# Retention scores for batches 1–7 moved to three split float32r matmuls, with high/low operand buffers, their producers on ScalarE and VectorE, and a new ordering semaphore

A Trainium2 kernel in raw Bass, reviewed for correctness before it was run.

## The reference

~~~python
import numpy as np
import jax
import jax.numpy as jnp
def _softmax(x, axis=-1):
    return jax.nn.softmax(x, axis=axis)
def _gelu(x):
    return jax.nn.gelu(x, approximate=True)
def _silu(x):
    return jax.nn.silu(x)
def _sigmoid(x):
    return jax.nn.sigmoid(x)
def _layernorm(x, axis=-1, eps=1e-05):
    m = jnp.mean(x, axis=axis, keepdims=True)
    v = jnp.var(x, axis=axis, keepdims=True)
    return (x - m) / jnp.sqrt(v + eps)
def _scatter_add(tgt, idx, src, axis=0):
    return tgt.at[idx].add(src)
def _segment_sum(src, seg, n):
    return jax.ops.segment_sum(src, seg, n)
kernel_name = 'mk_prb_d1_jaxref_r8_591e25'
def setup_inputs(seed: int=0):
    np.random.seed(seed)
    _w = jnp.asarray
    def _L0_attn_setup():
        import jax, jax.numpy as jnp
        import numpy as np
        EPS = 1e-05
        def xpos_rotate(x, offset=0, conjugate=False):
            b, s, h, dh = x.shape
            expoent = jnp.arange(0, dh, 2, dtype=jnp.float32) / dh
            angle = 10.0 ** (-4.0 * expoent)
            if conjugate:
                angle = -angle
            pos = jnp.arange(offset, s + offset, dtype=jnp.float32)
            nangle = pos[:, None] * angle[None, :]
            sin = jnp.sin(nangle)[None, :, None, :]
            cos = jnp.cos(nangle)[None, :, None, :]
            x0 = x[..., 0::2]
            x1 = x[..., 1::2]
            rot = jnp.stack([x0 * cos - x1 * sin, x0 * sin + x1 * cos], axis=-1)
            return rot.reshape(b, s, h, dh)
        def decay_mask(nseq, scale):
            idx = jnp.arange(nseq)
            diff = idx[:, None] - idx[None, :]
            mask = (diff >= 0).astype(scale.dtype)
            diff_c = jnp.maximum(diff, 0).astype(scale.dtype)
            logd = diff_c[None, :, :] * jnp.log(scale)[:, None, None]
            return jnp.exp(logd) * mask[None, :, :]
        def group_norm(R, gamma, beta, nheads):
            b, s, d = R.shape
            dh = d // nheads
            Rg = R.reshape(b, s, nheads, dh)
            mu = jnp.mean(Rg, axis=-1, keepdims=True)
            var = jnp.var(Rg, axis=-1, keepdims=True)
            Rn = (Rg - mu) * jax.lax.rsqrt(var + EPS)
            Rn = Rn * gamma.reshape(1, 1, nheads, dh) + beta.reshape(1, 1, nheads, dh)
            return Rn.reshape(b, s, d)
        key = jax.random.key(seed)
        ks = jax.random.split(key, 7)
        b, s, d, h = (2, 256, 128, 16)
        dh = d // h
        x = jax.random.normal(ks[0], (b, s, d), dtype=jnp.float32)
        std_qkv = float(np.sqrt(2.0 / (dh + d)))
        std_o = float(np.sqrt(2.0 / (d + d)))
        WQ = jax.random.normal(ks[1], (h, dh, d), dtype=jnp.float32) * std_qkv
        WK = jax.random.normal(ks[2], (h, dh, d), dtype=jnp.float32) * std_qkv
        WV = jax.random.normal(ks[3], (h, dh, d), dtype=jnp.float32) * std_qkv
        WO = jax.random.normal(ks[4], (d, d), dtype=jnp.float32) * std_o
        gamma = jnp.ones((d,), dtype=jnp.float32)
        beta = jnp.zeros((d,), dtype=jnp.float32)
        return {'x': x, 'WQ': WQ, 'WK': WK, 'WV': WV, 'WO': WO, 'gamma': gamma, 'beta': beta}
    _L0_attn_in = _L0_attn_setup()
    def _L0_ffn_setup():
        import jax, jax.numpy as jnp
        import numpy as np
        D_MODEL = 128
        D_HIDDEN = 512
        NUM_EXPERT = 8
        TOP_K = 2
        B, N = (1, 1024)
        def _expert_mlp(x, W1, b1, W2, b2, W3, b3):
            h = jax.nn.gelu(jnp.einsum('bnd,dh->bnh', x, W1) + b1, approximate=False)
            h = jax.nn.gelu(jnp.einsum('bnh,hk->bnk', h, W2) + b2, approximate=False)
            return jnp.einsum('bnh,hd->bnd', h, W3) + b3
        key = jax.random.key(seed)
        ks = jax.random.split(key, 8)
        s1 = 1.0 / np.sqrt(D_MODEL)
        s2 = 1.0 / np.sqrt(D_HIDDEN)
        return {'x': jax.random.normal(ks[0], (B, N, D_MODEL), jnp.float32), 'expert_tokens': jax.random.normal(ks[1], (NUM_EXPERT, D_MODEL), jnp.float32), 'W1': jax.random.normal(ks[2], (NUM_EXPERT, D_MODEL, D_HIDDEN), jnp.float32) * s1, 'b1': jnp.zeros((NUM_EXPERT, D_HIDDEN), jnp.float32), 'W2': jax.random.normal(ks[3], (NUM_EXPERT, D_HIDDEN, D_HIDDEN), jnp.float32) * s2, 'b2': jnp.zeros((NUM_EXPERT, D_HIDDEN), jnp.float32), 'W3': jax.random.normal(ks[4], (NUM_EXPERT, D_HIDDEN, D_MODEL), jnp.float32) * s2, 'b3': jnp.zeros((NUM_EXPERT, D_MODEL), jnp.float32)}
    _L0_ffn_in = _L0_ffn_setup()
    _d = {'L0_attn_x': _L0_attn_in['x'], 'L0_attn_WQ': _L0_attn_in['WQ'], 'L0_attn_WK': _L0_attn_in['WK'], 'L0_attn_WV': _L0_attn_in['WV'], 'L0_attn_WO': _L0_attn_in['WO'], 'L0_attn_gamma': _L0_attn_in['gamma'], 'L0_attn_beta': _L0_attn_in['beta'], 'L0_ffn_expert_tokens': _L0_ffn_in['expert_tokens'], 'L0_ffn_W1': _L0_ffn_in['W1'], 'L0_ffn_b1': _L0_ffn_in['b1'], 'L0_ffn_W2': _L0_ffn_in['W2'], 'L0_ffn_b2': _L0_ffn_in['b2'], 'L0_ffn_W3': _L0_ffn_in['W3'], 'L0_ffn_b3': _L0_ffn_in['b3']}
    _x0 = _d['L0_attn_x']
    _d['L0_attn_x'] = jax.random.normal(jax.random.fold_in(jax.random.key(seed), 1), (8, 256, 128), dtype=_x0.dtype)
    del _x0
    return _d
def reference(L0_attn_x, L0_attn_WQ, L0_attn_WK, L0_attn_WV, L0_attn_WO, L0_attn_gamma, L0_attn_beta, L0_ffn_expert_tokens, L0_ffn_W1, L0_ffn_b1, L0_ffn_W2, L0_ffn_b2, L0_ffn_W3, L0_ffn_b3):
    def _L0_attn_ref(x, WQ, WK, WV, WO, gamma, beta):
        import jax, jax.numpy as jnp
        import numpy as np
        EPS = 1e-05
        def xpos_rotate(x, offset=0, conjugate=False):
            b, s, h, dh = x.shape
            expoent = jnp.arange(0, dh, 2, dtype=jnp.float32) / dh
            angle = 10.0 ** (-4.0 * expoent)
            if conjugate:
                angle = -angle
            pos = jnp.arange(offset, s + offset, dtype=jnp.float32)
            nangle = pos[:, None] * angle[None, :]
            sin = jnp.sin(nangle)[None, :, None, :]
            cos = jnp.cos(nangle)[None, :, None, :]
            x0 = x[..., 0::2]
            x1 = x[..., 1::2]
            rot = jnp.stack([x0 * cos - x1 * sin, x0 * sin + x1 * cos], axis=-1)
            return rot.reshape(b, s, h, dh)
        def decay_mask(nseq, scale):
            idx = jnp.arange(nseq)
            diff = idx[:, None] - idx[None, :]
            mask = (diff >= 0).astype(scale.dtype)
            diff_c = jnp.maximum(diff, 0).astype(scale.dtype)
            logd = diff_c[None, :, :] * jnp.log(scale)[:, None, None]
            return jnp.exp(logd) * mask[None, :, :]
        def group_norm(R, gamma, beta, nheads):
            b, s, d = R.shape
            dh = d // nheads
            Rg = R.reshape(b, s, nheads, dh)
            mu = jnp.mean(Rg, axis=-1, keepdims=True)
            var = jnp.var(Rg, axis=-1, keepdims=True)
            Rn = (Rg - mu) * jax.lax.rsqrt(var + EPS)
            Rn = Rn * gamma.reshape(1, 1, nheads, dh) + beta.reshape(1, 1, nheads, dh)
            return Rn.reshape(b, s, d)
        b, s, d = x.shape
        h, dh, _ = WQ.shape
        Q = jnp.einsum('bsd,hud->bshu', x, WQ)
        K = jnp.einsum('bsd,hud->bshu', x, WK)
        V = jnp.einsum('bsd,hud->bshu', x, WV)
        Q = xpos_rotate(Q)
        K = xpos_rotate(K)
        QK = jnp.einsum('bihd,bjhd->bhij', Q, K)
        scale = 1.0 - 2.0 ** (-5.0 - jnp.arange(h, dtype=jnp.float32))
        D = decay_mask(s, scale)
        QKD = QK * D[None]
        R = jnp.einsum('bhij,bjhd->bihd', QKD, V)
        R = R.reshape(b, s, d)
        R = group_norm(R, gamma, beta, h)
        y = R @ WO
        return y
    def _L0_ffn_ref(x, expert_tokens, W1, b1, W2, b2, W3, b3):
        import jax, jax.numpy as jnp
        import numpy as np
        D_MODEL = 128
        D_HIDDEN = 512
        NUM_EXPERT = 8
        TOP_K = 2
        B, N = (1, 1024)
        def _expert_mlp(x, W1, b1, W2, b2, W3, b3):
            h = jax.nn.gelu(jnp.einsum('bnd,dh->bnh', x, W1) + b1, approximate=False)
            h = jax.nn.gelu(jnp.einsum('bnh,hk->bnk', h, W2) + b2, approximate=False)
            return jnp.einsum('bnh,hd->bnd', h, W3) + b3
        scores = jnp.einsum('bnd,ed->bne', x, expert_tokens)
        _, topk_idx = jax.lax.top_k(scores, TOP_K)
        outputs = jnp.zeros_like(x)
        num_expert = W1.shape[0]
        for i in range(num_expert):
            w = jnp.mean((topk_idx == i).astype(x.dtype), axis=-1, keepdims=True)
            y = _expert_mlp(x, W1[i], b1[i], W2[i], b2[i], W3[i], b3[i])
            outputs = outputs + y * w
        return outputs
    x = L0_attn_x
    xn = _layernorm(x, axis=-1)
    x = x + _L0_attn_ref(xn, L0_attn_WQ, L0_attn_WK, L0_attn_WV, L0_attn_WO, L0_attn_gamma, L0_attn_beta) + _L0_ffn_ref(xn, L0_ffn_expert_tokens, L0_ffn_W1, L0_ffn_b1, L0_ffn_W2, L0_ffn_b2, L0_ffn_W3, L0_ffn_b3)
    return x
_drawn_inputs = setup_inputs
def setup_inputs(seed=0):
    import zlib
    import numpy as np
    out = dict(_drawn_inputs(seed))
    spreads = {'L0_attn_gamma': (1.0, 0.2),
     'L0_attn_beta': (0.0, 0.1),
     'L0_ffn_b1': (0.0, 0.392),
     'L0_ffn_b2': (0.0, 0.1),
     'L0_ffn_b3': (0.0, 0.1)}
    factors = {}
    for name, (base, spread) in spreads.items():
        noise = np.random.default_rng([zlib.crc32(name.encode()), seed]).standard_normal(out[name].shape)
        drawn = base * np.exp(spread * noise) if base else spread * noise
        out[name] = jnp.asarray(drawn.astype(out[name].dtype))
    for name, factor in factors.items():
        out[name] = (out[name] * factor).astype(out[name].dtype)
    return out
~~~

## The kernel before

This version passed the check below.

Parts that the change does not touch are left out, as marked.

~~~python
import numpy as np
import concourse.bass as bass
from concourse import mybir
F32 = mybir.dt.float32
F32R = mybir.dt.float32r
BF16 = mybir.dt.bfloat16
F16 = mybir.dt.float16
I32 = mybir.dt.int32
U32 = mybir.dt.uint32
ALU = mybir.AluOpType
ACT = mybir.ActivationFunctionType
AX = mybir.AxisListType
NTOK, D, HID, NEXP = 2048, 128, 512, 8
NB, SEQ, NHEAD = 8, 256, 16
NPAIR, NONE = 16, 7
NT = 2 * NPAIR + NONE
NTP = 40
KINDS = "PPPPSPPSPPSPPSPPSPPPPSS"
NS = len(KINDS)
SLOTS, PLACE = [], []
for kind in KINDS:
    n, ones = len(PLACE), KINDS[:len(SLOTS)].count("S")
# ... lines 23 to 28 left out
W_N = 1160
STEPS = 4
RING = (0, 1, 2, 4, 5)
GN = 14
C_ID, C_MASK, C_BLK, C_CEN = 0, 128, 256, 384
C_TAB = 512
C_P = 1536
C_IT = 1537
C_K = 1577
C_L = 1593
C_SP = 1657
C_SR = 1658
C_W = 1659
C_T = 1667
C_B = 1683
C_CM = 1687
C_N = 1815
B_IO, B_TRI, B_ONE = 0, 128, 256
B_N = 384
W_Q, W_K, W_V, W_O, W_E, W_G = 0, 128, 256, 384, 512, 520
W_A = 522
# ... lines 50 to 83 left out
def moe_retention_kernel(nc, x, wts, wa, w2, cf, cb, out):
    def at(name, cols, dt, off, parts=128):
        return nc.alloc_sbuf_tensor_at(name, [parts, cols], dt, offset=off)
    room, place = [16512], {}
    def sb(name, cols, dt=F32):
        place[name] = room[0]
        t_ = at(name, cols, dt, room[0])
        room[0] += (cols * (2 if dt in (BF16, F16) else 4) + 31) // 32 * 32
        assert room[0] <= 229368, name
        return t_
    w2h = [sb(f"w2h{i}", 2048, F32R) for i in range(3)]
    w2l = [sb(f"w2l{i}", 2048, F32R) for i in range(3)]
    raw = [at(f"raw{i}", 2048, F32, place[f"w2l{i}"]) for i in range(3)]
    was = [sb(f"wa{i}", W_N) for i in range(5)]
    xg = [sb(f"xg{i}", 128) for i in range(8)]
    xs = [sb(f"xs{i}", 128) for i in range(2)]
    xfh, xfl = ([sb(f"xf{n}{i}", 256, F32R) for i in range(2)] for n in "hl")
    w1h, w1l = ([sb(f"w1{n}{i}", 512, F32R) for i in range(2)] for n in "hl")
    g1 = sb("g1", 1024)
    h1h = [sb(f"h1h{i}", 1024, F32R) for i in range(2)]
    h1l = [sb(f"h1l{i}", 1024, F32R) for i in range(2)]
    h2 = [sb(f"h2{i}", 1024) for i in range(2)]
    hs = [sb(f"hs{i}", 512) for i in range(2)]
    g2 = sb("g2", 512)
    ys = [sb(f"ys{i}", 128) for i in range(8)]
    ident = sb("ident", 128)
    gidx, sidx = sb("gidx", NTP, U32), sb("sidx", NTP, U32)
    exi = sb("exi", 1, I32)
    cs, tab, wt = sb("cs", 384), sb("tab", 1024), sb("wt", W_A)
    small, cbs = sb("small", C_CM - C_P), sb("cbs", B_N, F16)
    vsb = sb("vsb", 2048)
    qk, qs = sb("qk", 4096), sb("qs", 4096)
    qx = [sb(f"qx{i}", 1024) for i in range(2)]
    pt = [sb(f"pt{i}", 512) for i in range(4)]
    vm = [sb(f"vm{i}", 640) for i in range(2)]
    kt, smt, ec = sb("kt", 128), sb("smt", 128), sb("ec", 8)
    rt, sq, rn, ob = sb("rt", 256), sb("sq", 256), sb("rn", 256), sb("ob", 256)
    vr, hv, yn, tn = (sb(n, 32) for n in ("vr", "hv", "yn", "tn"))
    mv, st, rstd, nb, eps = sb("mv", 32), sb("st", 96), sb("rstd", 16), sb("nb", 16), sb("eps", 2)
    xn = at("xn", 2048, F32, place["w2l2"])
    cbf = at("cbf", B_N, F32, place["w2l1"])
    xrt = at("xrt", 2048, F32, place["w2h0"])
    cen = at("cen", 128, F32, place["w2h1"])
    xnt = at("xnt", 2048, F32, place["h1l0"])
    oh = [at(f"oh{i}", 1024, F16, place["h1h0"] + 2048 * i) for i in range(4)]
    bt = at("bt", 32 * NTP, F16, place["h20"])
    pio, tio = at("pio", 1024, F16, place["h21"]), at("tio", 16 * NTP, F16, place["h21"] + 2048)
    o = [place["h20"] + 2560]
    def scratch(name, cols, dt=F32):
        t_ = at(name, cols, dt, o[0])
        o[0] += (cols * (2 if dt in (BF16, F16) else 4) + 31) // 32 * 32
        return t_
    prod = scratch("prod", 256)
    past, sel = scratch("past", 16), scratch("sel", 1)
    assert o[0] <= place["g2"]
    o[0] = place["g1"]
    sc, s0, s1, eq, cm = (scratch(n, 128) for n in ("sc", "s0", "s1", "eq", "cm"))
    pick = scratch("pick", 256)
    assert o[0] <= place["h1h0"]
    o[0] = place["g2"]
    mx = scratch("mx", 16)
    msk = scratch("msk", 128, F16)
# ... lines 146 to 149 left out
    tbe = scratch("tbe", NTP)
    assert o[0] <= place["ys0"]
    ps = [nc.alloc_psum_tensor(f"ps{i}", [128, 512], F32) for i in range(8)]
    xnd = nc.dram_tensor("xnd", (NTOK, D), F32, kind="Internal").ap()
    cmask, cblk, ccen = (cs[:, 128 * i:128 * i + 128] for i in range(3))
    pcol = small[:, C_P - C_P:C_P - C_P + 1]
    iot = small[:, C_IT - C_P:C_IT - C_P + NTP]
    half_end = small[0:NS, C_SP - C_P:C_SP - C_P + 1]
    back_end = small[0:NS, C_SR - C_P:C_SR - C_P + 1]
    k128 = small[:, C_K - C_P:C_K - C_P + 16]
    lm8 = small[:, C_L - C_P:C_L - C_P + 64]
    tok = small[:, C_T - C_P:C_T - C_P + 16]
    wgt = small[:, C_W - C_P:C_W - C_P + 8]
    own = small[:, C_B - C_P:C_B - C_P + 4]
    b_io, b_tri, b_one = (cbs[:, 128 * i:128 * i + 128] for i in range(3))
    S = nc.alloc_semaphore
    V, A, G, T, P = nc.vector, nc.scalar, nc.gpsimd, nc.tensor, nc.sync
    r3 = lambda ap, a, b: ap.rearrange("p (a b) -> p a b", a=a, b=b)
    mm = lambda o_, l, r, s=True, p=True: T.matmul(o_, l, r, start=s, stop=p, skip_group_check=True)
    d_x, d_g, d_w2, d_wa, d_qs = ([S(f"d_{n}{i}") for i in range(k)] for n, k in
                            (("x", 4), ("g", 8), ("w2", 3), ("wa", 5), ("qs", 4)))
    d_small, d_id, d_we, d_cen, d_wt, d_tab, d_cs, d_cb, d_xn, d_out, d_s = (
        S(f"d_{n}") for n in ("small", "id", "we", "cen", "wt", "tab", "cs", "cb", "xn", "out", "s"))
    v_eps, v_ec, v_bn, v_mv, v_rs, v_nb, v_xn, v_cb, v_disp, v_bt, v_oh = (
        S(f"v_{n}") for n in ("eps", "ec", "bn", "mv", "rs", "nb", "xn", "cb", "disp", "bt", "oh"))
    v_t, v_rot, v_p, v_smt, v_gn, v_rn = (S(f"v_{n}") for n in ("t", "rot", "p", "smt", "gn", "rn"))
    v_h1l, v_w2l, v_ys, v_xl, v_w1l = (S(f"v_{n}") for n in ("h1l", "w2l", "ys", "xl", "w1l"))
    a_sd, a_xn, a_ev, a_qx, a_kt, a_vm, a_rt, a_sq, a_an, a_y = (
        S(f"a_{n}") for n in ("sd", "xn", "ev", "qx", "kt", "vm", "rt", "sq", "an", "y"))
    a_xf, a_g1, a_h1h, a_h2, a_w2h, a_w1h, a_b3 = (S(f"a_{n}") for n in ("xf", "g1", "h1h", "h2", "w2h", "w1h", "b3"))
    g_vz, g_exp = S("g_vz"), S("g_exp")
    t_ec, t_u, t_sc, t_cnt, t_tb = (S(f"t_{n}") for n in ("ec", "u", "sc", "cnt", "tb"))
    t_kt, t_s, t_qk, t_av, t_cross, t_cen, t_back, t_y = (
        S(f"t_{n}") for n in ("kt", "s", "qk", "av", "cross", "cen", "back", "y"))
    t_gT, t_l1, t_l2, t_l3 = (S(f"t_{n}") for n in ("gT", "l1", "l2", "l3"))
    mvv = mv[:].rearrange("p (t k) -> p t k", k=2)
    psd = ps[3][:, 256:392]
    xt = x.rearrange("(t p) d -> p t d", p=128)
    xv = xn[:].rearrange("p (t d) -> p t d", d=128)
    ov = out.rearrange("(b p c) d -> b p c d", p=128, c=2)
    first = lambda i: SLOTS[i][0]
    last = lambda i: SLOTS[i][-1]
    wid = lambda i: 128 * len(SLOTS[i])
    ones_to = [sum(len(ts) == 1 for ts in SLOTS[:i]) for i in range(NS)]
    split = lambda i: i > 0 and len(SLOTS[i]) == 2
    split_to = [sum(split(j) for j in range(i + 1)) for i in range(NS)]
    slot_of = {t: i for i, ts in enumerate(SLOTS) for t in ts}
    TWO = [i for i in range(NS) if len(SLOTS[i]) == 2 or i in (4, 7, 10, 13, 16)]
    steps_of = {i: [2 * TWO.index(i) + 1, 2 * TWO.index(i) + 2] if i in TWO else [] for i in range(NS)}
    parts = lambda i: (steps_of[i][:1], steps_of[i][1:]) if len(SLOTS[i]) == 2 else (steps_of[i], [])
    gap = lambda i, h: parts(i)[h]
    def scored(f):
        b, k = divmod(f, STEPS)
        return [("sc", 8 * b + 2 * k + g) for g in range(4)] if b < NB and k in (0, 2) else []
    order = scored(0) + [("xt", 0), ("l1", 0), ("l1", 1), ("l2", 0), ("xt", 1)] + [("l1", t) for t in SLOTS[1]]
    order += [("xt", 2), ("l2", 1)] + scored(2)
# ... lines 206 to 215 left out
    big = {u: n for n, u in enumerate(order)}
    ring = lambda u: ps[RING[big[u] % 5]]
    def emptied(u):
        kind, t = u
        if kind == "sc":
            return ev_sem(t)
        if kind == "xt":
            return (v_xl, split_to[t]) if split(t) else (a_xf, t + 1)
        if kind == "l1":
            return a_g1, t + 1
        return a_h2, t + 1
    UNITS = [("r", 0), ("r", 1), ("r", 2), ("r", 3), ("x", 0), ("x", 1), ("q", 0), ("v", 0), ("k", 0), ("x", 2), ("q", 1),
             ("k", 1), ("v", 1), ("x", 3), ("q", 2), ("k", 2), ("v", 2), ("q", 3), ("k", 3), ("v", 3)]
    unit = {u: n for n, u in enumerate(UNITS)}
    UBANK = (0, 1, 2, 4, 5, 6, 7)
    ubank = lambda u: ps[UBANK[unit[u] % 7]]
    all_units = len(UNITS)
    ev_sem = lambda n: (v_p, n + 1)
    adds = []
    for i in range(NS):
        if i >= 2:
            adds.append(("s", i - 2))
        adds += [("y", f // STEPS - 2) for f in steps_of[i] if f % STEPS == 0 and 2 <= f // STEPS < NB + 2]
    adds += [("s", NS - 2), ("s", NS - 1)]
    added, total = {}, 0
    for u in adds:
        n = 16 * len(SLOTS[u[1]]) if u[0] == "s" else 16
        added[u] = (total, total + n)
        total += n
    D_MSK, D_POS, D_DST, D_IDX, D_ALL = 12, 18, 33, 35, 37
    def sync():
        def expert(i):
            return nc.sync.value_load(exi[i:i + 1, 0:1], min_val=0, max_val=NEXP - 1)
        def load_small(i, e):
            if i >= 5:
                P.wait_ge(v_ys, last(i - 5) + 1)
            P.dma_start(r3(was[i % 5][:], 4, W_N // 4),
                        wa[bass.ds(e, 1)].rearrange("e p (c k) -> (e p) c k", c=4)).then_inc(d_wa[i % 5], 16)
        def load_second(i, e):
            if i >= 3:
                P.wait_ge(t_l2, last(i - 3) + 1)
            P.dma_start(r3(raw[i % 3][:], 4, 512),
                        w2[bass.ds(e, 1)].rearrange("e (c p) k -> p (e c) k", p=128)).then_inc(d_w2[i % 3], 16)
        def swap(j):
            P.wait_ge(a_ev, unit["k", j] + 1)
            c = slice(1024 * j, 1024 * j + 1024)
            for h in range(2):
                P.dma_start(qs[h:128:2, c], qk[1 - h:128:2, c]).then_inc(d_qs[j], 16)
        for i in range(4):
            P.dma_start(xv[:, 4 * i:4 * i + 4, :], xt[:, 4 * i:4 * i + 4, :]).then_inc(d_x[i], 16)
        P.dma_start(small[:], cf[:, C_P:C_CM]).then_inc(d_small, 16)
        P.dma_start(cbf[:], cb).then_inc(d_cb, 16)
        P.dma_start(wt[:, 0:W_E], wts[:, 0:W_E]).then_inc(d_wt, 16)
# ... lines 269 to 271 left out
        for half in range(2):
            P.wait_ge(a_xn, 6 + 8 * half)
            ts = slice(8 * half, 8 * half + 8)
            P.dma_start(xnd.rearrange("(t p) d -> p t d", p=128)[:, ts, :], xv[:, ts, :]).then_inc(d_xn, 16)
        swap(0)
# ... lines 277 to 301 left out
            load_second(i, e)
    def scalar():
        def sqrt_x(h):
            A.wait_ge(v_mv, 2 * h + 2)
            A.activation(rstd[:, 8 * h:8 * h + 8], mvv[:, 8 * h:8 * h + 8, 1], ACT.Sqrt, bias=eps[:, 0:1]).then_inc(a_sd, 1)
        def norm_x(t):
            if t in (1, 8):
                A.wait_ge(v_nb, t // 8 + 1)
            if t % 4 == 0 or t == 1:
                A.wait_ge(t_u, unit["r", t // 4] + 1)
            c = slice(128 * t, 128 * t + 128)
            A.activation(xn[:, c], xn[:, c], ACT.Identity, bias=nb[:, t:t + 1], scale=rstd[:, t:t + 1]).then_inc(a_xn, 1)
        def empty(u):
            kind, j = u
            A.wait_ge(t_u, unit[u] + 1)
            if kind in ("r", "x", "v"):
                A.copy({"r": xrt, "x": xnt, "v": vsb}[kind][:, 512 * j:512 * j + 512], ubank(u)[:]).then_inc(a_ev, 1)
            else:
                n = 0 if kind == "q" else 256
                A.copy(r3(qk[:, 1024 * j:1024 * j + 1024], 2, 512)[:, :, n:n + 256], r3(ubank(u)[:], 2, 256)).then_inc(a_ev, 1)
        def spread_q(b):
            A.wait_ge(v_rot, b + 1)
            if b >= 2:
                A.wait_ge(t_qk, 8 * (b - 1))
            for m in range(4):
                e = A.activation(r3(qx[b % 2][:], 2, 512)[:, :, 128 * m:128 * m + 128],
                                 r3(qk[:, 512 * b:512 * b + 256], 2, 128), ACT.Copy, scale=own[:, m:m + 1])
            e.then_inc(a_qx, 1)
        def half_b3(i):
            A.wait_ge(d_wa[i % 5], 16 * (i // 5 + 1))
            b3 = was[i % 5][:, W_B3:W_B3 + 128]
            A.activation(b3, b3, ACT.Copy, scale=0.5).then_inc(a_b3, 1)
        def unpack_v(b):
            if b:
                A.wait_ge(t_av, 8 * b)
            else:
                A.wait_ge(g_vz, 2)
                A.wait_ge(a_ev, all_units)
            for c in range(2):
                e = A.copy(vm[c][:].rearrange("p (g m u) -> p g m u", g=4, m=4)[:, :, :, 0:8],
                           vsb[:, 256 * b + 128 * c:256 * b + 128 * c + 128].rearrange("p (g m u) -> p g m u", g=4, m=4))
            e.then_inc(a_vm, 1)
        def copy_kt(b):
            A.wait_ge(t_kt, b + 1)
            if b:
                A.wait_ge(t_s, b)
            A.copy(kt[:], ps[7][:, 256:384]).then_inc(a_kt, 1)
        def copy_rt(b):
            A.wait_ge(t_av, 8 * b + 8)
            if b + 1 < NB:
                A.wait_ge(t_kt, b + 2)
            if b:
                A.wait_ge(t_cen, b)
            A.copy(rt[:], ps[7][:, 0:256]).then_inc(a_rt, 1)
        def square(b):
            A.wait_ge(t_cen, b + 1)
# ... lines 358 to 363 left out
        def copy_y(b):
            A.wait_ge(t_y, b + 1)
            if b:
                A.wait_ge(d_s, added["y", b - 1][1])
            A.copy(ob[:], ps[6][:, 0:256]).then_inc(a_y, 1)
        def step(f):
            b, k = divmod(f, STEPS)
            before, here = 1 <= b <= NB, b < NB
            if k == 0:
                if before:
                    copy_rt(b - 1)
                if here:
                    copy_kt(b)
                    unpack_v(b)
            if k == 1 and before:
                square(b - 1)
            if k == 3 and before:
                affine(b - 1)
            if k == 0 and 2 <= b < NB + 2:
                copy_y(b - 2)
            if k == 2 and b + 1 < NB:
                spread_q(b + 1)
        def w2_high(i):
            A.wait_ge(d_w2[i % 3], 16 * (i // 3 + 1))
            if i >= 3:
                A.wait_ge(t_l2, last(i - 3) + 1)
            A.copy(w2h[i % 3][:], raw[i % 3][:]).then_inc(a_w2h, 1)
        def copy_xf(i):
            n = wid(i)
            A.wait_ge(t_gT, last(i) + 1)
            if i >= 2:
                A.wait_ge(t_l1, last(i - 2) + 1)
            bank = ring(("xt", i))
            if i == 0:
                A.copy(xs[0][:], bank[:, 0:128])
                A.copy(xs[1][:], bank[:, 128:256]).then_inc(a_xf, 1)
            else:
                A.copy((xfh if n == 256 else xs)[i % 2][:], bank[:, 0:n]).then_inc(a_xf, 1)
        def w1_high(i):
            A.wait_ge(d_wa[i % 5], 16 * (i // 5 + 1))
            if i >= 2:
                A.wait_ge(t_l1, last(i - 2) + 1)
            A.copy(w1h[i % 2][:], was[i % 5][:, W_1:W_1 + 512]).then_inc(a_w1h, 1)
        def gelu1(t):
            i = slot_of[t]
# ... lines 409 to 428 left out
        def h1_high(t):
# ... lines 430 to 432 left out
            if i >= 2:
                A.wait_ge(t_l2, last(i - 2) + 1)
            A.copy(h1h[i % 2][:, cols], g1[:, cols]).then_inc(a_h1h, 1)
        def gelu2(t):
            i = slot_of[t]
# ... lines 438 to 508 left out
    def vector():
# ... lines 510 to 520 left out
        def best(k):
# ... lines 522 to 530 left out
            dstep(V.tensor_tensor(eqv, pd3 if k == 0 else scv, per_t(mx[:]), ALU.is_equal))
            V.wait_ge(d_small, 16)
            chained()
            dstep(V.tensor_tensor(eqv, eqv, per_e(wgt), ALU.mult))
# ... lines 535 to 557 left out
        def slots_of_tokens():
# ... lines 559 to 563 left out
            chained()
            dstep(V.tensor_scalar(far[:], far[:], -128.0, 128.0 * (NT - 1), ALU.mult, ALU.add))
            dstep(V.tensor_tensor(s1v, r3(psd[:, 0:128], 16, 8), per_e(lim[:]), ALU.is_ge))
            chained()
            dstep(V.tensor_tensor(s1v, s1v, per_e(far[:]), ALU.mult))
            dstep(V.scalar_tensor_tensor(s0v, per_e(pc[:, 0:8]), 256.0, r3(psd[:, 0:128], 16, 8), ALU.mult, ALU.add))
            chained()
            dstep(V.tensor_tensor(s0[:], s0[:], s1[:], ALU.add))
            chained()
            dstep(V.tensor_tensor(r3(prod[:], 2, 128), r3(pick[:], 2, 128),
                                  s0[:].unsqueeze(1).to_broadcast([128, 2, 128]), ALU.mult))
            chained()
            dstep(V.tensor_reduce(dst[:], r3(prod[:], 32, 8), AX.X, ALU.add))
            chained()
            dstep(V.tensor_copy(dsi[:], dst[:]))
# ... lines 579 to 584 left out
        def tile_rows(j):
            if j == 0:
                V.wait_ge(v_disp, D_DST)
            rows = r3(bt[:, 16 * NTP * j:16 * NTP * (j + 1)], NTP, 16)
            V.tensor_tensor(rows, r3(tio[:], NTP, 16), dtf[:, 16 * j:16 * j + 16].unsqueeze(1).to_broadcast([128, NTP, 16]),
                            ALU.is_equal).then_inc(v_bt, 1)
            V.wait_ge(v_bt, 2 * j + 1)
            V.tensor_tensor(rows, rows, tok16[:, 0:16].unsqueeze(1).to_broadcast([128, NTP, 16]), ALU.mult).then_inc(v_bt, 1)
        def one_hots(q):
            V.wait_ge(v_disp, D_DST)
            V.tensor_tensor(r3(oh[q][:], 128, 8), r3(pio[:], 128, 8),
                            dpf[:, 8 * q:8 * q + 8].unsqueeze(1).to_broadcast([128, 128, 8]),
                            ALU.is_equal).then_inc(v_oh, 1)
        def wide_counts():
            V.wait_ge(d_small, 16)
            V.tensor_copy(tok16[:, 0:16], tok).then_inc(v_cb, 1)
            V.tensor_copy(r3(tio[:], NTP, 16), iot.unsqueeze(2).to_broadcast([128, NTP, 16])).then_inc(v_cb, 1)
            V.tensor_copy(r3(pio[:], 128, 8), cbf[:, 0:128].unsqueeze(2).to_broadcast([128, 128, 8])).then_inc(v_cb, 1)
        def index_lists():
            V.wait_ge(t_tb, 1)
            dstep(V.tensor_scalar(tbg[:], psd[:, 0:NTP], -1.0, 0.0, ALU.add, ALU.max))
            chained()
            dstep(V.tensor_copy(gidx[:], tbg[:]))
            dstep(V.tensor_scalar(tbe[:], psd[:, 0:NTP], 0.0, 4096.0, ALU.is_equal, ALU.mult))
            chained()
            dstep(V.tensor_tensor(sidx[:], tbe[:], tbg[:], ALU.add))
# ... lines 611 to 619 left out
        def scales(h):
            hs = slice(8 * h, 8 * h + 8)
            V.wait_ge(a_sd, h + 1)
            V.reciprocal(rstd[:, hs], rstd[:, hs]).then_inc(v_rs, 1)
            V.wait_ge(v_rs, h + 1)
            V.scalar_tensor_tensor(nb[:, hs], mvv[:, hs, 0], -1.0, rstd[:, hs], ALU.mult, ALU.mult).then_inc(v_nb, 1)
        def norm_x(t):
            V.wait_ge(t_u, unit["r", t // 4] + 1)
            c = slice(128 * t, 128 * t + 128)
            V.tensor_scalar(xn[:, c], xn[:, c], mv[:, 2 * t:2 * t + 1], rstd[:, t:t + 1], ALU.subtract,
                            ALU.mult).then_inc(v_xn, 1)
        def rotate_begin(b):
            w = slice(512 * b, 512 * b + 512)
            V.wait_ge(d_qs[b // 2], 32)
            V.wait_ge(d_tab, 16)
            V.tensor_tensor(qk[:, w], qk[:, w], tab[:, 0:512], ALU.mult).then_inc(v_t, 1)
        def rotate_end(b):
            w = slice(512 * b, 512 * b + 512)
            V.tensor_tensor(qs[:, w], qs[:, w], tab[:, 512:1024], ALU.mult).then_inc(v_t, 1)
            V.wait_ge(v_t, 2 * b + 2)
            V.tensor_tensor(qk[:, w], qk[:, w], qs[:, w], ALU.add).then_inc(v_rot, 1)
        def rotate(b):
            rotate_begin(b)
            rotate_end(b)
        def evac(n):
            V.wait_ge(t_qk, n + 1)
            if n >= 4:
                V.wait_ge(t_av, n - 3)
            V.wait_ge(d_cs, 16)
            V.tensor_tensor(r3(pt[n % 4][:], 4, 128), r3(ring(("sc", n))[:], 4, 128),
                            cmask.unsqueeze(1).to_broadcast([128, 4, 128]), ALU.mult).then_inc(v_p, 1)
        def mask_s(b):
            V.wait_ge(t_s, b + 1)
            if b:
                V.wait_ge(t_cross, b)
            V.tensor_tensor(smt[:], ps[7][:, 384:512], cblk, ALU.mult).then_inc(v_smt, 1)
        def norm(b):
            V.wait_ge(a_sq, b + 1)
            if b:
                V.wait_ge(v_rn, b)
            V.tensor_reduce(vr[:], r3(sq[:], 32, 8), AX.X, ALU.add).then_inc(v_gn, 1)
            V.wait_ge(v_gn, GN * b + 1)
            V.tensor_scalar(hv[:], vr[:], -0.0625, -0.5e-5, ALU.mult, ALU.add).then_inc(v_gn, 1)
            V.tensor_scalar(vr[:], vr[:], 0.125, 1e-5, ALU.mult, ALU.add).then_inc(v_gn, 1)
            V.wait_ge(v_gn, GN * b + 3)
            V.tensor_scalar(tn[:].bitcast(I32), vr[:].bitcast(I32), 1, None, ALU.logical_shift_right).then_inc(v_gn, 1)
            V.wait_ge(v_gn, GN * b + 4)
            V.tensor_scalar(yn[:].bitcast(I32), tn[:].bitcast(I32), -1, 1597463007, ALU.mult, ALU.add).then_inc(v_gn, 1)
            for k in range(3):
                V.wait_ge(v_gn, GN * b + 3 * k + 5)
                V.tensor_tensor(tn[:], yn[:], yn[:], ALU.mult).then_inc(v_gn, 1)
                V.wait_ge(v_gn, GN * b + 3 * k + 6)
                V.tensor_tensor(tn[:], tn[:], hv[:], ALU.mult).then_inc(v_gn, 1)
                V.wait_ge(v_gn, GN * b + 3 * k + 7)
                V.scalar_tensor_tensor(yn[:], tn[:], 1.5, yn[:], ALU.add, ALU.mult).then_inc(v_gn, 1)
            V.wait_ge(v_gn, GN * (b + 1))
            if b:
                V.wait_ge(t_back, b)
            V.tensor_tensor(r3(rn[:], 32, 8), r3(ps[6][:, 0:256], 32, 8), yn[:].unsqueeze(2).to_broadcast([128, 32, 8]),
                            ALU.mult).then_inc(v_rn, 1)
        def step(f):
            b, k = divmod(f, STEPS)
            if k == 1 and b < NB:
                mask_s(b)
            if k in (0, 2) and b < NB:
                for n in range(8 * b + 2 * k, 8 * b + 2 * k + 4):
                    evac(n)
            if k == 1 and 1 <= b <= NB:
                norm(b - 1)
            if k == 3 and b + 2 < NB:
                rotate(b + 2)
        def h1_low(t):
            i = slot_of[t]
            cols = slice(512 * (t - first(i)), 512 * (t - first(i)) + 512)
            V.wait_ge(a_h1h, 2 * split_to[i] - 1 + t - first(i))
            if i >= 2:
                V.wait_ge(t_l2, last(i - 2) + 1)
            V.tensor_tensor(h1l[i % 2][:, cols], g1[:, cols], h1h[i % 2][:, cols], ALU.subtract).then_inc(v_h1l, 1)
        def w2_low(i, half):
            cols = slice(1024 * half, 1024 * half + 1024)
            V.wait_ge(a_w2h, split_to[i])
            V.tensor_tensor(w2l[i % 3][:, cols], raw[i % 3][:, cols], w2h[i % 3][:, cols].bitcast(F32),
                            ALU.subtract).then_inc(v_w2l, 1)
        def w1_low(i):
            V.wait_ge(a_w1h, split_to[i])
            if i >= 2:
                V.wait_ge(t_l1, last(i - 2) + 1)
            V.tensor_tensor(w1l[i % 2][:], was[i % 5][:, W_1:W_1 + 512], w1h[i % 2][:].bitcast(F32),
                            ALU.subtract).then_inc(v_w1l, 1)
        def x_low(i):
            V.wait_ge(a_xf, i + 1)
            if i >= 2:
                V.wait_ge(t_l1, last(i - 2) + 1)
            V.tensor_tensor(xfl[i % 2][:], ring(("xt", i))[:, 0:256], xfh[i % 2][:].bitcast(F32),
                            ALU.subtract).then_inc(v_xl, 1)
        def out3(t):
            i = slot_of[t]
# ... lines 717 to 720 left out
            V.wait_ge(a_b3, i + 1)
            V.scalar_tensor_tensor(ys[t % 8][:], ps[3][:, half:half + 128], 0.5, was[i % 5][:, W_B3:W_B3 + 128], ALU.mult,
                                   ALU.add).then_inc(v_ys, 1)
        V.memset(eps[:], 1e-5).then_inc(v_eps, 1)
# ... lines 725 to 763 left out
        for i in range(1, NS):
            if i >= 2:
                for t in SLOTS[i - 2]:
                    out3(t)
            if i + 2 < NS and split(i + 2):
                x_low(i + 2)
                w1_low(i + 2)
            after = SLOTS[i + 1] if i + 1 < NS and split(i + 1) else ()
            for t in after:
                h1_low(t)
# ... lines 774 to 780 left out
    def gpsimd():
        def expert_of_slot():
            G.memset(past[0:NS], 0.0).then_inc(g_exp, 1)
            G.wait_ge(g_exp, 1)
            G.wait_ge(d_small, 16)
            G.wait_ge(v_disp, D_POS)
            G.tensor_scalar(past[0:NS, 0:7], pc[0:NS, 1:8], half_end, None, ALU.is_le).then_inc(g_exp, 1)
# ... lines 788 to 793 left out
            G.wait_ge(g_exp, 7)
            G.tensor_scalar(past[0:NS, 0:1], past[0:NS, 0:1], past[0:NS, 8:9], sel[0:NS], ALU.subtract, ALU.mult).then_inc(g_exp, 1)
            G.wait_ge(g_exp, 8)
            G.tensor_scalar(exi[0:NS], past[0:NS, 0:1], past[0:NS, 8:9], None, ALU.add).then_inc(g_exp, 1)
# ... lines 798 to 845 left out
    def tensor():
# ... lines 847 to 850 left out
        def keep_running(n):
            mm(ps[7][:, 0:n], vm[0][:, 0:128], vm[0][:, 0:n])
        def centre_experts():
            T.wait_ge(d_we, 16)
            T.wait_ge(d_cen, 16)
            mm(ps[7][:, 0:8], cen[:], wt[:, W_E:W_E + 8]).then_inc(t_ec, 1)
        def transpose_raw(g):
            if g == 0:
                T.wait_ge(d_id, 16)
            bank = empty_bank(("r", g))
            T.wait_ge(d_x[g], 16)
            for t in range(4 * g, 4 * g + 4):
                e = T.transpose(bank[:, 128 * (t % 4):128 * (t % 4) + 128], xn[:, 128 * t:128 * t + 128], ident[:])
            e.then_inc(t_u, 1)
        def transpose_x(g):
            bank = empty_bank(("x", g))
            if g == 0:
                T.wait_ge(v_xn, 2)
            T.wait_ge(a_xn, 4 * g + 2)
            for t in range(4 * g, 4 * g + 4):
                e = T.transpose(bank[:, 128 * (t % 4):128 * (t % 4) + 128], xn[:, 128 * t:128 * t + 128], ident[:])
            e.then_inc(t_u, 1)
        def expert_scores(g):
# ... lines 874 to 876 left out
            for t in range(4 * g, 4 * g + 4):
                e = mm(psd[:, 8 * t:8 * t + 8], xrt[:, 128 * t:128 * t + 128], ec[:])
            if g == 3:
                e.then_inc(t_sc, 1)
        def project(kind, j):
            bank = empty_bank((kind, j))
            T.wait_ge(a_ev, unit["x", j] + 1)
            if kind == "q" and j == 0:
                T.wait_ge(d_wt, 16)
            w = W_Q if kind == "q" else W_K
            mm(bank[:], wt[:, w:w + 128], xnt[:, 512 * j:512 * j + 512]).then_inc(t_u, 1)
        def project_v(j):
            bank = empty_bank(("v", j))
            for k in range(4):
                e = mm(bank[:, 128 * k:128 * k + 128], xnt[:, 512 * j + 128 * k:512 * j + 128 * k + 128],
                       wt[:, W_V:W_V + 128])
            e.then_inc(t_u, 1)
        def count_slots():
            mv3 = r3(msk[:], 16, 8)
            T.wait_ge(v_disp, D_MSK)
            T.wait_ge(v_cb, 1)
            mm(psd[:, 0:128], b_tri, msk[:], True, False)
            for t in range(16):
                e = mm(r3(psd[:, 8 * (t + 1):136], 16 - t, 8), b_one, mv3[:, t:t + 1, :].to_broadcast([128, 16 - t, 8]),
                       False, t == 15)
            e.then_inc(t_cnt, 1)
        def place_tokens(q):
            T.wait_ge(v_bt, 2 if q < 2 else 4)
            T.wait_ge(v_oh, q + 1)
            for i in range(8 * q, 8 * q + 8):
                e = mm(psd[:, 0:NTP], r3(oh[q][:], 128, 8)[:, :, i % 8], r3(bt[:, 16 * NTP * (i // 16):16 * NTP * (i // 16 + 1)], NTP, 16)[:, :, i % 16], i == 0,
                       i == 31)
            if q == 3:
                e.then_inc(t_tb, 1)
        def k_trans(b):
            T.wait_ge(v_rot, b + 1)
            if b == 0:
                T.wait_ge(a_ev, all_units)
            T.transpose(ps[7][:, 256:384], qk[:, 512 * b + 256:512 * b + 384], ident[:]).then_inc(t_kt, 1)
        def s_mat(b):
            T.wait_ge(a_kt, b + 1)
            mm(ps[7][:, 384:512], kt[:], vsb[:, 256 * b:256 * b + 128]).then_inc(t_s, 1)
        def score(b, c):
            T.wait_ge(a_qx, b + 1)
            k0 = 512 * b + 256 + 128 * c
            for g in range(4):
                bank = free_bank(("sc", 8 * b + 4 * c + g))
                rows = slice(32 * g, 32 * g + 32)
                mm(bank[:], qk[rows, k0:k0 + 128], qx[b % 2][rows, 512 * c:512 * c + 512]).then_inc(t_qk, 1)
        def cross(b):
            T.wait_ge(v_smt, b + 1)
            mm(ps[7][:, 128:256], smt[:], qk[:, 512 * b + 128:512 * b + 256], True, False).then_inc(t_cross, 1)
        def av(b, c):
            T.wait_ge(a_vm, b + 1)
            if b and c == 0:
                T.wait_ge(a_rt, b)
            for m in range(4):
                for g in range(4):
                    n = 8 * b + 4 * c + g
                    if m == 0:
                        T.wait_ge(*ev_sem(n))
                    e = mm(ps[7][32 * g:32 * g + 32, 128 * c:128 * c + 128],
                           vm[c][:, 160 * g + 32 * m:160 * g + 32 * m + 32],
                           pt[n % 4][:, 128 * m:128 * m + 128], c == 0 and m == 0, m == 3)
                    if m == 3:
                        e.then_inc(t_av, 1)
        def centre(b):
            T.wait_ge(a_rt, b + 1)
            if b:
                T.wait_ge(a_y, b)
            for c in range(2):
                e = mm(ps[6][:, 128 * c:128 * c + 128], rt[:, 128 * c:128 * c + 128], ccen)
            e.then_inc(t_cen, 1)
        def back(b):
            T.wait_ge(v_rn, b + 1)
            for c in range(2):
                e = T.transpose(ps[6][:, 256 + 128 * c:384 + 128 * c], rn[:, 128 * c:128 * c + 128], ident[:])
            e.then_inc(t_back, 1)
        def w_out(b):
            T.wait_ge(a_an, b + 1)
            for c in range(2):
                e = mm(ps[6][:, 128 * c:128 * c + 128], sq[:, c:256:2], wt[:, W_O:W_O + 128])
            e.then_inc(t_y, 1)
        def step(f):
            b, k = divmod(f, STEPS)
            before, here = 1 <= b <= NB, b < NB
            if k == 0:
                if here:
                    k_trans(b)
                    score(b, 0)
                if 2 <= b < NB + 2:
                    w_out(b - 2)
            elif k == 1:
# ... lines 970 to 972 left out
                if before:
                    centre(b - 1)
            elif k == 2 and here:
                score(b, 1)
            elif k == 3:
# ... lines 978 to 980 left out
                if before:
                    back(b - 1)
        def free_bank(u):
            n = big[u]
            if n >= 5:
                T.wait_ge(*emptied(order[n - 5]))
            return ring(u)
        def trans_x(i):
            bank = free_bank(("xt", i))
            for t in SLOTS[i]:
                T.wait_ge(d_g[t % 8], 16 * (t // 8 + 1))
                half = 128 * (t - first(i))
                T.transpose(bank[:, half:half + 128], xg[t % 8][:], ident[:]).then_inc(t_gT, 1)
        def layer1(t):
            i = slot_of[t]
            n = wid(i)
            if split(i):
                T.wait_ge(v_xl, split_to[i])
                T.wait_ge(v_w1l, split_to[i])
            else:
                T.wait_ge(a_xf, i + 1)
                T.wait_ge(d_wa[i % 5], 16 * (i // 5 + 1))
            bank = free_bank(("l1", t))
            for k in range(512 // n):
                out_ = bank[:, n * k:n * k + n]
# ... lines 1006 to 1145 left out
def kernel(**inputs):
# ... lines 1147 to 1165 left out
    aps = {k: nc.dram_tensor(f"in_{k}", v.shape, mybir.dt.from_np(v.dtype), kind="ExternalInput").ap()
           for k, v in arrays.items()}
    out = nc.dram_tensor("out_0", (NTOK, D), F32, kind="ExternalOutput").ap()
# ... lines 1169 to 1172 left out
~~~

## The change

The score matmuls of the retention block run in plain fp32. For every batch but the first, the change splits the rotated K and the masked Q into a rounded float32r high part and a float32r remainder. It then sums low·high, high·low and high·high in PSUM to keep close to fp32 accuracy with faster passes. ScalarE writes the high parts, VectorE the low parts. The low Q tiles reuse columns of `qs` that the rotation no longer needs, and batch 0 keeps the fp32 path because those columns are still live then.

~~~diff
--- before.py
+++ after.py
@@ -112,9 +112,12 @@
     cs, tab, wt = sb("cs", 384), sb("tab", 1024), sb("wt", W_A)
     small, cbs = sb("small", C_CM - C_P), sb("cbs", B_N, F16)
     vsb = sb("vsb", 2048)
     qk, qs = sb("qk", 4096), sb("qs", 4096)
-    qx = [sb(f"qx{i}", 1024) for i in range(2)]
+    qxh = [sb(f"qxh{i}", 1024, F32R) for i in range(2)]
+    qxl = [at(f"qxl{i}", 1024, F32R, place["qs"] + 4096 * (1 - i)) for i in range(2)]
+    kh, kl = ([sb(f"k{n}{i}", 256, F32R) for i in range(2)] for n in "hl")
+    qx0 = at("qx0", 1024, F32, place["qxh0"])
     pt = [sb(f"pt{i}", 512) for i in range(4)]
     vm = [sb(f"vm{i}", 640) for i in range(2)]
     kt, smt, ec = sb("kt", 128), sb("smt", 128), sb("ec", 8)
     rt, sq, rn, ob = sb("rt", 256), sb("sq", 256), sb("rn", 256), sb("ob", 256)
@@ -171,9 +174,9 @@
     d_small, d_id, d_we, d_cen, d_wt, d_tab, d_cs, d_cb, d_xn, d_out, d_s = (
         S(f"d_{n}") for n in ("small", "id", "we", "cen", "wt", "tab", "cs", "cb", "xn", "out", "s"))
     v_eps, v_ec, v_bn, v_mv, v_rs, v_nb, v_xn, v_cb, v_disp, v_bt, v_oh = (
         S(f"v_{n}") for n in ("eps", "ec", "bn", "mv", "rs", "nb", "xn", "cb", "disp", "bt", "oh"))
-    v_t, v_rot, v_p, v_smt, v_gn, v_rn = (S(f"v_{n}") for n in ("t", "rot", "p", "smt", "gn", "rn"))
+    v_t, v_rot, v_ql, v_p, v_smt, v_gn, v_rn = (S(f"v_{n}") for n in ("t", "rot", "ql", "p", "smt", "gn", "rn"))
     v_h1l, v_w2l, v_ys, v_xl, v_w1l = (S(f"v_{n}") for n in ("h1l", "w2l", "ys", "xl", "w1l"))
     a_sd, a_xn, a_ev, a_qx, a_kt, a_vm, a_rt, a_sq, a_an, a_y = (
         S(f"a_{n}") for n in ("sd", "xn", "ev", "qx", "kt", "vm", "rt", "sq", "an", "y"))
     a_xf, a_g1, a_h1h, a_h2, a_w2h, a_w1h, a_b3 = (S(f"a_{n}") for n in ("xf", "g1", "h1h", "h2", "w2h", "w1h", "b3"))
@@ -322,10 +325,12 @@
         def spread_q(b):
             A.wait_ge(v_rot, b + 1)
             if b >= 2:
                 A.wait_ge(t_qk, 8 * (b - 1))
+            if b:
+                A.copy(kh[b % 2][:], qk[:, 512 * b + 256:512 * b + 512])
             for m in range(4):
-                e = A.activation(r3(qx[b % 2][:], 2, 512)[:, :, 128 * m:128 * m + 128],
+                e = A.activation(r3((qxh[b % 2] if b else qx0)[:], 2, 512)[:, :, 128 * m:128 * m + 128],
                                  r3(qk[:, 512 * b:512 * b + 256], 2, 128), ACT.Copy, scale=own[:, m:m + 1])
             e.then_inc(a_qx, 1)
         def half_b3(i):
             A.wait_ge(d_wa[i % 5], 16 * (i // 5 + 1))
@@ -640,8 +645,20 @@
             V.tensor_tensor(qk[:, w], qk[:, w], qs[:, w], ALU.add).then_inc(v_rot, 1)
         def rotate(b):
             rotate_begin(b)
             rotate_end(b)
+        def qk_low(b):
+            V.wait_ge(a_qx, b + 1)
+            if b >= 2:
+                V.wait_ge(t_qk, 8 * (b - 1))
+            else:
+                V.wait_ge(d_small, 16)
+            V.tensor_tensor(kl[b % 2][:], qk[:, 512 * b + 256:512 * b + 512], kh[b % 2][:].bitcast(F32), ALU.subtract)
+            for m in range(4):
+                cols = lambda a: r3(a, 2, 512)[:, :, 128 * m:128 * m + 128]
+                e = V.scalar_tensor_tensor(cols(qxl[b % 2][:]), r3(qk[:, 512 * b:512 * b + 256], 2, 128), own[:, m:m + 1],
+                                           cols(qxh[b % 2][:].bitcast(F32)), ALU.mult, ALU.subtract)
+            e.then_inc(v_ql, 1)
         def evac(n):
             V.wait_ge(t_qk, n + 1)
             if n >= 4:
                 V.wait_ge(t_av, n - 3)
@@ -687,8 +704,10 @@
             if k == 1 and 1 <= b <= NB:
                 norm(b - 1)
             if k == 3 and b + 2 < NB:
                 rotate(b + 2)
+            if k == 3 and b + 1 < NB:
+                qk_low(b + 1)
         def h1_low(t):
             i = slot_of[t]
             cols = slice(512 * (t - first(i)), 512 * (t - first(i)) + 512)
             V.wait_ge(a_h1h, 2 * split_to[i] - 1 + t - first(i))
@@ -916,14 +935,25 @@
         def s_mat(b):
             T.wait_ge(a_kt, b + 1)
             mm(ps[7][:, 384:512], kt[:], vsb[:, 256 * b:256 * b + 128]).then_inc(t_s, 1)
         def score(b, c):
-            T.wait_ge(a_qx, b + 1)
+            if b:
+                T.wait_ge(v_ql, b)
+            else:
+                T.wait_ge(a_qx, 1)
             k0 = 512 * b + 256 + 128 * c
-            for g in range(4):
-                bank = free_bank(("sc", 8 * b + 4 * c + g))
-                rows = slice(32 * g, 32 * g + 32)
-                mm(bank[:], qk[rows, k0:k0 + 128], qx[b % 2][rows, 512 * c:512 * c + 512]).then_inc(t_qk, 1)
+            ks, qs_ = slice(128 * c, 128 * c + 128), slice(512 * c, 512 * c + 512)
+            three = ((kl, qxh), (kh, qxl), (kh, qxh))
+            for n in range(3 if b else 1):
+                for g in range(4):
+                    bank = free_bank(("sc", 8 * b + 4 * c + g))
+                    rows = slice(32 * g, 32 * g + 32)
+                    if b:
+                        e = mm(bank[:], three[n][0][b % 2][rows, ks], three[n][1][b % 2][rows, qs_], n == 0, n == 2)
+                    else:
+                        e = mm(bank[:], qk[rows, k0:k0 + 128], qx0[rows, qs_])
+                    if n == (2 if b else 0):
+                        e.then_inc(t_qk, 1)
         def cross(b):
             T.wait_ge(v_smt, b + 1)
             mm(ps[7][:, 128:256], smt[:], qk[:, 512 * b + 128:512 * b + 256], True, False).then_inc(t_cross, 1)
         def av(b, c):
~~~

## The check

The check is the build for the chip, then a run in the instruction-level simulator with its race detector on. The run must end, and the outputs must be finite and agree with the reference within bounds. The ways it can end:

A. it passes
B. a data race: two accesses to the same memory (SBUF, PSUM or DRAM) that nothing orders, a PSUM bank conflict among them
C. a semaphore race: a wait that different increments can meet, or an increment or clear that is not ordered with a wait and can change what the wait sees
D. deadlock or hang: instructions wait on each other for ever, whether the build finds the cycle, the simulator stops, or the run times out
E. NaN or inf turns up in an output or on the way
F. wrong values: finite, but they differ from the reference by more than the check allows
G. a read of memory that was never written or still holds another tile's data, or an access out of bounds
H. the build refuses the kernel: no space, an operand or instruction that the hardware rules do not allow, or a check of the builder such as low-precision accumulation
I. the chip stops the program with an error

## The review, before the run

**Reuse of `qs` (highest data risk).** `qxl[1]` lies on `qs` columns 0–1023, used by rotations 0 and 1. `qxl[0]` lies on columns 1024–2047, used by rotations 2 and 3.
- `qk_low(1)` runs at step 3, after rotations 0 and 1.
- `qk_low(2)` runs at step 7, where `rotate(b + 2)` is `rotate(3)` and stands before `qk_low(b + 1)`. The last reader of columns 1536–2047 is therefore earlier in the same VectorE queue.
- That leaves a same-engine write-after-read with no wait. `norm` already does this: `hv` reads `vr`, then `vr` is overwritten.
- The swap DMAs into these columns are covered by `V.wait_ge(d_qs[b // 2], 32)`. Swaps 2 and 3 land at column 2048 and beyond.

**Double buffers.** `kh`, `qxh`, `kl` and `qxl` are indexed by `b % 2`.
- Both writers wait `t_qk >= 8 * (b - 1)` for b >= 2, meaning all scores of batch b-2.
- VectorE's reads of `kh` and `qxh` precede `v_ql`, which precedes those scores, so they are covered too.
- `qx0` aliases `qxh0`. Its rewrite at b=2 waits `t_qk >= 8`, the end of batch 0.

**Producer to PE.** `score` waits `v_ql >= b`. `qk_low(b)` waited `a_qx >= b + 1`, so ScalarE's writes are ordered transitively. `qk_low(1..7)` gives exactly seven increments. Only the last of several instructions increments, as `spread_q` already did on ScalarE.

**PSUM.** The four `g` units take four distinct banks of the ring of five, and each row tile keeps its own bank. Per bank the flags are start, middle, stop. The PSUM page of the Trainium skill says `first_mm` clears bits only in its own bank, so interleaving four groups over four banks is sound. `t_qk` still rises four times per call, on the pass `n == 2`, after which PE leaves the bank alone. Repeated `free_bank` waits are idempotent.

**Uninitialised reads.** `kh[0]`, `kl[0]` and `qxl[0]` are first used at b=2, after being written. `qk_low(0)` is never called. Columns match: `kh` holds K at 512b+256, and `ks` picks 128c. The Q layouts of `qxl` and `qxh` are identical.

**Space.** `sb` grows by 4096 bytes. Summing the allocations from 16512 gives 228064, below the asserted 229368.

**Dtypes.** All float32r operands are written through float32r handles, and both matmul operands agree in dtype. Aliasing F32 and F32R handles was already done with `raw` and `w2l`. float32r with K=32 row slices is new here. M is 128, so no partial column group arises.

**Numerics.** Where `own` is zero, the low part is 0 − 0. The dropped low·low term is second order. The routing scores do not use this path.

**Liveness (least trust).** PE at step 4b now waits for VectorE step 4b−1, which falls in the same slot i=2b−1. Before, it waited for ScalarE two steps earlier.
- VectorE reaches that step only after `x_low(i + 2)`, `w1_low(i + 2)` and `h1_low(i + 1)`.
- In two-tile slots the visible slot-0 order puts layer 1 of the next slot and `("xt", i + 2)` before the scores of gap 1. If the later slots follow it, the fourth score bank already waited on `x_low`, so most of this dependency existed.
- The tight cases are the single-tile slots 7 (steps 15, 16) and 13 (27, 28), where both steps share gap 0.
- There the scores must already follow layer 1 of the next slot. Otherwise its second tile would need a bank that `evac` frees only after `h1_low`, and the old version would have hung.
- The place of `trans_x(i + 2)`, and of ScalarE's `copy_xf` and `w1_high` relative to `copy_y`, is in omitted lines. Were any of them behind the score step, a cycle would close.
- `qk_low`'s own waits, on ScalarE step 4b−2 and old scores, are weaker than ones VectorE already makes.

Grouping the four units before any `t_qk` adds no cycle. The four `evac` calls are consecutive and already needed all four banks.

Chances: A 66%, B 6%, C 1%, D 14%, E 1%, F 4%, G 1%, H 6%, I 1%.

Forecast: A.

## The result

The version failed with a data race.

~~~text
RaceCondition: Single-core race (core 0)
WRITE(qxl0_113) without proper synchronization with prior op READ(qs_110) which is DVE instruction #163, but this WRITE is only synchronized with DVE instructions through #162.
Prior Instruction I-1948 : DVE TensorTensor wait:S[v_t]>=8 out=[dt.float32@qk_109_set+1536:[[4096, 128], [1, 512]]] in=[dt.float32@qk_109_set+1536:[[4096, 128], [1, 512]], dt.float32@qs_110_set+1536:[[4096, 128], [1, 512]]] op=AluOpType.add  update:S[v_rot]++1
Current Instruction I-1952 : DVE TensorScalarPtr out=[dt.float32r@qxl0_113_set:[[1024, 128], [512, 2], [1, 128]]] in=[dt.float32@qk_109_set+1024:[[4096, 128], [1, 256]], dt.float32@small_106_set+147:[[151, 128], [1, 1]], dt.float32@qxh0_111_set:[[1024, 128], [512, 2], [1, 128]]] op0=AluOpType.mult reverse0=False op1=AluOpType.subtract reverse1=False apply_transpose=False is_tensor_scalar_addr=False is_scalar_tensor_tensor=True is_tensor_tensor_scan=False negate_second_output=False 
Prior Instruction Traceback:
  File
~~~

## The repair

A later version passed the same check. Against the failing version:

~~~diff
--- before.py
+++ after.py
@@ -642,18 +642,20 @@
             w = slice(512 * b, 512 * b + 512)
             V.tensor_tensor(qs[:, w], qs[:, w], tab[:, 512:1024], ALU.mult).then_inc(v_t, 1)
             V.wait_ge(v_t, 2 * b + 2)
             V.tensor_tensor(qk[:, w], qk[:, w], qs[:, w], ALU.add).then_inc(v_rot, 1)
         def rotate(b):
             rotate_begin(b)
             rotate_end(b)
         def qk_low(b):
             V.wait_ge(a_qx, b + 1)
+            if b <= 2:
+                V.wait_ge(v_rot, b + 2)
             if b >= 2:
                 V.wait_ge(t_qk, 8 * (b - 1))
             else:
                 V.wait_ge(d_small, 16)
             V.tensor_tensor(kl[b % 2][:], qk[:, 512 * b + 256:512 * b + 512], kh[b % 2][:].bitcast(F32), ALU.subtract)
             for m in range(4):
                 cols = lambda a: r3(a, 2, 512)[:, :, 128 * m:128 * m + 128]
                 e = V.scalar_tensor_tensor(cols(qxl[b % 2][:]), r3(qk[:, 512 * b:512 * b + 256], 2, 128), own[:, m:m + 1],
                                            cols(qxh[b % 2][:].bitcast(F32)), ALU.mult, ALU.subtract)
~~~

## Why

**The lines.** `qxl = [at(f"qxl{i}", 1024, F32R, place["qs"] + 4096 * (1 - i)) ...]` puts `qxl[0]` 4096 bytes into `qs`, on fp32 columns 1024–2047. Rotation `b` uses `qs` columns `512 * b` to `512 * b + 511`, so rotations 2 and 3 share memory with `qxl[0]`. Rotations 0 and 1 share memory with `qxl[1]`.

**The order of events.** In VectorE's `step(7)`, `b` is 1 and `k` is 3. It issues `rotate(3)` and then `qk_low(2)`.
- The last instruction of `rotate(3)` is the add into `qk`. It reads `qs` columns 1536–2047. This is the tool's I-1948: offset 1536 is 512 · 3, and `v_t>=8` is 2 · 3 + 2. Its completion raises `v_rot`.
- `qk_low(2)` waits `a_qx >= 3` and `t_qk >= 8`, writes `kl[0]`, then starts the four `qxl[0]` writes.
- I-1952 is the one with `m = 0`. `small` offset 147 is `C_B - C_P` = 1683 − 1536, and `qk` offset 1024 is 512 · 2. It writes `qxl[0]` columns 0–127 and 512–639, which are `qs` columns 1024–1151 and 1536–1663.

The second block overlaps what the add reads.

**Why nothing orders them.** `a_qx >= 3` comes from `spread_q(2)`, which waited `v_rot >= 3`. That covers the adds of rotations 0 to 2 only. `t_qk >= 8` concerns the scores of batch 0. The add's own wait on `v_t` shows that the multiply before it has finished, which fits the message's "only synchronized with DVE instructions through #162". Nothing between the add and that write waits for its completion, which is `v_rot` reaching 4. The checker does not take VectorE's program order as ordering this write after that read.

**The other trips.** `qk_low(1)` writes `qs` columns 0–1023. Their last readers are the adds of rotations 0 and 1. `a_qx >= 2` implies `spread_q(1)` ran after `v_rot >= 2`, so these are ordered through ScalarE. From batch 4 on, rotations use columns outside both aliases.

**The repair.** The two added lines `if b <= 2:` and `V.wait_ge(v_rot, b + 2)` are its whole content. For `b = 2` the wait is `v_rot >= 4`, exactly the completion of the reported add. This is a real completion wait, so it cures the hazard rather than hiding it. It cannot hang, since `rotate(3)` stands earlier in the same queue. Later VectorE instructions inherit the ordering, so batches 4 and 6 need no further wait.

For `b = 1` the wait is `v_rot >= 3`, the completion of rotation 2. That rotation reads columns 1024–1535, which `qxl[1]` does not touch, so by this arithmetic the trip needed no new wait. A form with the wait for `b = 2` alone is not run.

**Not settled.** In `norm`, the `hv` instruction reads `vr` and the next one overwrites `vr` with no wait between, and that code passed. There both instructions walk `vr` with the same access pattern, while here the patterns differ. Whether that difference is the reason is not shown.

## On a chip

Harm on a chip looks unlikely, but no chip run is shown. The Trainium skill's VectorE page measures stale data for a same-engine read after write without a semaphore, and says one intervening DVE op removes it. It measures no write after read between two instructions, and here the `kl` subtract also stands between the add and the `qxl[0]` write.

## The review in hindsight

The review found the exact place and then excused it: "That leaves a same-engine write-after-read with no wait. `norm` already does this: `hv` reads `vr`, then `vr` is overwritten." It took one accepted pair as showing that the checker would accept this one too. The two cases were not compared. `norm`'s pair goes over one tensor with one access pattern, while `qxl[0]` overlaps `qs` under another name and another pattern.

The same function held contrary evidence. At its top `if b: V.wait_ge(v_rn, b)` makes VectorE wait for its own previous multiply, which read `yn`, before `norm` writes `yn` again. That is a same-engine wait placed after a read and before an overwrite, so program order was not treated as enough.

Counting the waits confirms that no semaphore supplied the missing order. `a_qx >= 3` carries only `v_rot >= 3`, and the last reader of columns 1536–2047 is the fourth `v_rot` increment. The review saw that `rotate(3)` "stands before" `qk_low(2)` with no wait, and took queue order as enough.

The largest share of the doubt, 14%, went to liveness, and the repaired version, which keeps the same order of steps, passed; B received 6%.

## What to carry to other kernels

When a new buffer is laid over an old one, name the last reader of every overlapped column and the semaphore value that proves that reader finished. Being earlier in the same engine's queue did not satisfy this race detector for this pair. Follow each wait back to the highest increment it carries: here `a_qx >= 3` stopped at `v_rot` 3, one short of the reader. One accepted unsynchronised pair does not show that another will be accepted: `norm`'s pair passed and this one did not, for a reason that is not shown, so look for a completion wait for the new pair rather than leaning on the old one.
